# A change to a kernel

A Trainium2 kernel in Tile for eight cores. Each change is traced through the code before it is run; then its result is given, and at the end why.

## The inputs

From the reference program:

~~~python
kernel_name = 'mk_vit_tower_cls_d1_tok_img1024_r4_cc322e'
~~~

The reference program's inputs, by name, type and shape, before any split over the cores:

~~~text
x: bfloat16 [8, 256, 256, 1]
cls_tok: bfloat16 [1, 1, 256]
L0_tok_Wa: bfloat16 [1024, 1]
L0_tok_ba: bfloat16 [1]
L0_tok_Wd1: bfloat16 [3072, 3]
L0_tok_bd1: bfloat16 [3]
L0_tok_Wd2: bfloat16 [12288, 3]
L0_tok_bd2: bfloat16 [3]
L0_tok_Wd3: bfloat16 [49152, 3]
L0_tok_bd3: bfloat16 [3]
L0_attn_proj: bfloat16 [16, 16, 64]
L0_attn_w_qkv: bfloat16 [768, 256]
L0_attn_w_out: bfloat16 [256, 256]
L0_attn_b_out: bfloat16 [256]
L0_attn_gamma: bfloat16 [256]
L0_attn_beta: bfloat16 [256]
L0_attn_w1: bfloat16 [1024, 256]
L0_attn_b1: bfloat16 [1024]
L0_attn_w2: bfloat16 [256, 1024]
L0_attn_b2: bfloat16 [256]
L0_ffn_rw1: bfloat16 [256, 1024]
L0_ffn_rb1: bfloat16 [1024]
L0_ffn_rw2: bfloat16 [1024, 8]
L0_ffn_rb2: bfloat16 [8]
L0_ffn_w1: bfloat16 [8, 256, 1024]
L0_ffn_b1: bfloat16 [8, 1024]
L0_ffn_w2: bfloat16 [8, 1024, 256]
L0_ffn_b2: bfloat16 [8, 256]
~~~

## The kernel

This version passes the check below. Parts that the changes do not touch are left out, as marked.

~~~python
import ml_dtypes
import numpy as np
import concourse.bass as bass
from concourse import mybir
from concourse.libnrt import ArmIdentity
from concourse.replica_groups import get_dma_mask_from_physical
BF = mybir.dt.bfloat16
F32 = mybir.dt.float32
I32 = mybir.dt.int32
AF = mybir.ActivationFunctionType
OP = mybir.AluOpType
AX = mybir.AxisListType
N = 257
def input_shard_spec():
    return {"x": (("core_a", "core_b", "hbm"), None, None, None)}
def _consts():
    def filt(n):
        w = 128 // n
        lo = np.zeros((n, 128)); hi = np.zeros((n, 128))
# ... lines 20 to 28 left out
    lo = np.zeros((128, 256)); hi = np.zeros((128, 256))
# ... lines 30 to 45 left out
    eye = np.eye(128)
# ... lines 47 to 56 left out
    row0 = np.zeros((128, 128))
    row0[0] = 1
# ... lines 59 to 61 left out
def kernel(tc, ins, outs):
# ... lines 63 to 65 left out
    with ExitStack() as es:
        sb = es.enter_context(tc.sbuf_pool(name="sb", bufs=1))
        wk = es.enter_context(tc.sbuf_pool(name="wk", bufs=2))
        _body(tc, nc, ins, out, sb, wk, packs)
from contextlib import ExitStack
def _body(tc, nc, ins, out, sb, wk, packs):
    V, S, P, T, D = nc.vector, nc.scalar, nc.gpsimd, nc.tensor, nc.sync
    def mm(o, l, r, start=True, stop=True):
        return T.matmul(o, l, r, start=start, stop=stop)
    def psA(name):
        return ps.tile([128, 2, 512], F32, name=name, tag="A", bufs=2)
    def psB(name, dt=F32, n=512):
        return ps.tile([128, n], dt, name=name, tag="B", bufs=4)
# ... lines 79 to 82 left out
    def zeros(name, shape, val=0.0, pool=None):
        t = (pool or sb).tile(shape, BF, name=name)
        V.memset(t[:], val)
        return t
    ps_cm = tc.psum_pool(name="ps", bufs=1)
    sa_cm = tc.sbuf_pool(name="sa", bufs=1)
    sa = sa_cm.__enter__()
    ps = ps_cm.__enter__()
    with tc.manual_schedule(engines={mybir.EngineType.PE, mybir.EngineType.Activation, mybir.EngineType.DVE, mybir.EngineType.Pool, mybir.EngineType.SP}):
        E = mybir.EngineType
        wz = zeros("wz", [128, 128])
        brow = zeros("brow", [128, 3, 3])
# ... lines 95 to 106 left out
        clsc = sb.tile([128, 2], BF, name="clsc")
        with nc.allow_non_contiguous_dma("tiny bias rows"):
            P.dma_start(out=brow[0:1, 0, :], in_=ins["L0_tok_bd3"][:].unsqueeze(0))
            P.dma_start(out=brow[0:1, 1, :], in_=ins["L0_tok_bd2"][:].unsqueeze(0))
            P.dma_start(out=brow[64:65, 1, :], in_=ins["L0_tok_bd1"][:].unsqueeze(0))
            P.dma_start(out=brow[64:65, 2, 0:1], in_=ins["L0_tok_ba"][:].unsqueeze(0))
        P.dma_start(out=sta[64:96], in_=ins["L0_tok_Wa"][:, :].rearrange("(i j) o -> i (j o)", i=32))
        with nc.allow_non_contiguous_dma("cls column"):
            P.dma_start(out=clsc[:], in_=ins["cls_tok"][:, :, :].rearrange("a b (r c) -> c (a b r)", c=128))
# ... lines 116 to 119 left out
        vr = zeros("vr", [128, 128])
# ... lines 121 to 130 left out
        br = sb.tile([128, 256], BF, name="br")
        mb2 = sb.tile([128, 256], BF, name="mb2")
        b1r = sb.tile([128, 1024], BF, name="b1r")
        def small_loads2():
            P.memset(rb2[:], 0.0)
            P.memset(br[:], 0.0)
            P.memset(mb2[:], 0.0)
            P.memset(b1r[:], 0.0)
            with nc.allow_non_contiguous_dma("small router weights"):
                P.dma_start(out=rw2[:], in_=ins["L0_ffn_rw2"][:, :].rearrange("(t p) c -> p t c", p=128))
                P.dma_start(out=rb2[0:1], in_=ins["L0_ffn_rb2"][:].unsqueeze(0))
            P.dma_start(out=mb2[0:8], in_=ins["L0_ffn_b2"][:, :])
            P.dma_start(out=b1r[0:8], in_=ins["L0_ffn_b1"][:, :])
# ... lines 144 to 152 stand in the diff
                r.append(t[:, o:o + w])
                o += w
            return r
        ones, half, bo, lev = split(cb, (128, 128, 128, 128))
        eye, pm, kvm, ones256 = split(cm, (128, 8, 64, 128))
        il1, ig1, ilo, ihi = split(ci, (256,) * 4)
        icl1, iclo, Cm = split(cj, (256, 256, 512))
        Cm = Cm.rearrange("p (t c) -> p t c", t=2)
        tri, row0 = split(cd, (128, 128))
        eps5 = sb.tile([128, 1], F32, name="eps5")
        V.memset(eps5[:], 1e-5)
# ... lines 164 to 170 stand in the diff
        V.memset(msk9[:, :, 0:1], 0.0)
        eone = sb.tile([128, 8, N], BF, name="eone")
        kon = sb.tile([1, 5], I32, name="kon")
        for i_, v_ in enumerate((1, 2, 3, 8, 512)):
            V.memset(kon[:, i_:i_ + 1], v_)
        DD = zeros("DD", [96, 4, 96], pool=sa)
        pr2 = zeros("pr2", [96, 3, 3, 64], pool=sa)
        pra = zeros("pra", [96, 3, 32], pool=sa)
        kct = zeros("kct", [128, 128])
        def dum(n):
            wps = psB("wps")
            wps = wps[:, 0:128]
            for _ in range(n):
                mm(wps, wz[:], wz[:])
        dum(20)
# ... lines 186 to 188 left out
        for ct in range(2):
            u = psB("u")
# ... lines 191 to 199 left out
            else:
                S.copy(U[:, ct], u[:, 0:448])
        for c in range(2):
            S.copy(W3[:, c], wd3[:, :, :, c])
        V.tensor_copy(W3[:, 2], wd3[:, :, :, 2])
        for c in range(3):
            P.tensor_copy(W2[:, c], st[:, :, :, c])
        dum(4)
        c1p = psB("c1p")
        c1v = c1p[:, 0:512].rearrange("p (s t j) -> p s t j", s=4, t=2)
        dp = psB("dp")
        dv2 = dp[:, 0:384].rearrange("p (a s j) -> p s a j", a=2, s=2)
        c1w = c1p[:, 0:512].rearrange("p (a s t j) -> p s a t j", a=2, s=2, t=2)
        for ct in range(2):
            mm(c1w[:, 0, :, ct, :], U[:, ct, 128:256], F[:, 0:128].rearrange("p (g j) -> p g j", g=2))
            mm(c1v[:, 1, ct, :], U[:, ct, 0:128], F[:, 64:128])
        for ct in range(2):
            for c0, n, f0 in ((ct * 32, 32, 128), (64 + ct * 16, 16, 224)):
                mm(dv2[0:96, 0, :, c0:c0 + n], U[:, ct, 256:352], F[:, f0:f0 + 2 * n].rearrange("p (g j) -> p g j", g=2))
                mm(dv2[0:96, 1, :, c0:c0 + n], U[:, ct, 352:448], F[:, f0 + n:f0 + 3 * n].rearrange("p (g j) -> p g j", g=2))
        C1 = sa.tile([128, 3, 128], BF, name="C1")
        S.copy(C1[:].rearrange("p s j -> p (s j)"), c1p[:, 0:384])
        dpv = dp[:, 0:384].rearrange("p (s j) -> p s j", s=4)
        S.copy(DD[64:96, :, 64:96], dpv[64:96, :, 64:96])
        S.copy(DD[0:64, 0:3, 0:64], dpv[0:64, 0:3, 0:64])
        pr1 = sa.tile([128, 3, 384], BF, name="pr1")
        def pr2b():
            V.tensor_tensor(pr2[64:96, :, :, 0:32], W2[64:96, :, :, 0:32], DD[64:96, 0:3, 64:96].unsqueeze(1).to_broadcast([32, 3, 3, 32]), OP.mult)
        P.tensor_tensor(pra[64:96, 0], sta[64:96], DD[64:96, 3, 64:96], OP.mult)
        V.tensor_tensor(pr1[:], W3[:].rearrange("p c s j -> p c (s j)"),
                        C1[:].rearrange("p s j -> p (s j)").unsqueeze(1).to_broadcast([128, 3, 384]), OP.mult)
        V.tensor_tensor(pr2[0:64], W2[0:64], DD[0:64, 0:3, 0:64].unsqueeze(1).to_broadcast([64, 3, 3, 64]), OP.mult)
        pr2b()
        a1 = psB("a1")
        ab = psA("ab")
        b1 = psB("b1")
# ... lines 236 to 242 left out
        lgp = psB("lgp")
# ... lines 244 to 271 left out
        def cp(eng, dst, src):
            if eng == "S":
                S.copy(dst, src)
            else:
                V.tensor_copy(dst, src)
# ... lines 277 to 299 left out
        def w1prep(it, g, eng):
# ... lines 301 to 303 left out
            cp(eng, w1t[:, it, g * 512:(g + 1) * 512], pt[:])
        dum(4)
        lgt = sb.tile([128, 3, 3], F32, name="lgt")
        V.tensor_reduce(lgt[:], lgv, AX.X, OP.add)
# ... lines 308 to 310 left out
        V.tensor_tensor(ex[:], lgt[:], mx[:].unsqueeze(2).to_broadcast([128, 3, 3]), OP.subtract)
        S.activation(ex[:], ex[:], AF.Exp)
        fp = psA("fp")
        for ct in range(2):
            mm(fp[:, ct], wqkv[:, 2, ct * 128:(ct + 1) * 128], pbd[:, 0].rearrange("p h f -> p (h f)"))
        S.copy(wf[:, 0, 0:512], fp[:, 0])
        sm = sb.tile([128, 3], F32, name="sm")
        V.tensor_reduce(sm[:], ex[:], AX.X, OP.add)
        V.reciprocal(sm[:], sm[:])
        ww = sb.tile([128, 3, 3], F32, name="ww")
        V.tensor_tensor(ww[:], ex[:], sm[:].unsqueeze(2).to_broadcast([128, 3, 3]), OP.mult)
# ... lines 322 to 328 left out
        S.activation(tv1[:], ab[:, 0, 0:256], AF.Copy, scale=ww[:, 0, 1:2])
        V.tensor_scalar(tl1[:], a1[:, 0:256], ww[:, 0, 0:1], None, OP.mult)
        S.activation(tv2[:], ab[0:96, 1, 0:256], AF.Copy, scale=ww[0:96, 1, 1:2])
        V.scalar_tensor_tensor(th1[:], a1[:, 256:512], ww[:, 0, 2:3], tv1[:], OP.mult, OP.add)
        S.activation(ta2[:], ab[0:96, 1, 256:512], AF.Copy, scale=ww[0:96, 2, 0:1])
        V.scalar_tensor_tensor(th2[:], b1[0:96, 256:512], ww[0:96, 1, 2:3], tv2[:], OP.mult, OP.add)
        V.scalar_tensor_tensor(tl2[:], b1[0:96, 0:256], ww[0:96, 1, 0:1], ta2[:], OP.mult, OP.add)
        S.copy(wf[:, 1, 0:512], fp[:, 1])
        fold(1, 0, "S")
        fold(1, 1, "V")
        dum(6)
        xc0 = psA("xc0")
        cs = [slice(0, 128), slice(128, 256)]
        for ct in range(2):
            for kt in range(2):
                mm(xc0[:, ct, 256:257], Cm[:, kt, cs[ct]], clsc[:, kt:kt + 1], start=(kt == 0), stop=(kt == 1))
        for ct in range(2):
            mm(xc0[:, ct, 0:256], icl1[:, cs[ct]], tl1[:], stop=False)
            mm(xc0[:, ct, 0:256], ig1[:, cs[ct]], th1[:], start=False, stop=False)
        for ct in range(2):
            mm(xc0[:, ct, 0:256], ihi[0:96, cs[ct]], th2[:], start=False, stop=False)
            mm(xc0[:, ct, 0:256], iclo[0:96, cs[ct]], tl2[:], start=False, stop=True)
        H = [(0, 128), (128, 129)]
        def mmh(o, lh, y, h_, start=False, stop=False):
            c0, n = H[h_]
            for kt in range(2):
                mm(o[:, c0:c0 + n], lh(kt), y[h_][:, kt], start=(start and kt == 0), stop=(stop and kt == 1))
        def norm(xc, name, fill=lambda: None, pre=lambda: None, post=lambda: None):
            y = [sb.tile([128, 2, n], BF, name=f"{name}{h_}") for h_, (_, n) in enumerate(H)]
            sqs = []
            for c0, n in H:
                sq = wk.tile([128, 2, 129], BF, name=name + "sq", tag="sq", bufs=4)
                S.activation(sq[:, :, 0:n], xc[:, :, c0:c0 + n], AF.Square)
                sqs.append(sq)
            pre()
            one = name == "y1"
            vs = [psB(name + "var") for _ in range(1 if one else 2)]
            var = [vs[0][:, 0:128], vs[0][:, 128:N]] if one else [vs[0][:, 0:128], vs[1][:, 0:129]]
            for v_, sq, (c0, n) in zip(var, sqs, H):
                for kt in range(2):
                    mm(v_, ones256, sq[:, kt, 0:n], start=(kt == 0), stop=(kt == 1))
            fill()
            rs = [wk.tile([128, N], F32, name=name + "rs", tag="rs", bufs=4) for _ in vs]
            for r_, v_, n in zip(rs, [vs[0][:, 0:N]] if one else var, (N,) if one else (128, 129)):
                if name in ("x0", "y1"):
                    S.activation(r_[:, 0:n], v_, AF.Ln, bias=eps5[:])
                    S.activation(r_[:, 0:n], r_[:, 0:n], AF.Exp, scale=-0.5)
                else:
                    S.activation(r_[:, 0:n], v_, AF.Abs_reciprocal_sqrt, bias=eps5[:])
            for i, (c0, n) in enumerate(H):
                r_ = rs[0][:, c0:c0 + n] if one else rs[i][:, 0:n]
                V.tensor_tensor(y[i][:], xc[:, :, c0:c0 + n], r_.unsqueeze(1).to_broadcast([128, 2, n]), OP.mult)
# ... lines 381 to 387 stand in the diff
            pvs.append(trans(4))
            dum(14)
        def post0():
            for dst, pv in zip((wq, wv), pvs):
                S.copy(dst[:].rearrange("p t c -> p (t c)"), pv[:])
        def pre0():
            w1prep(0, 0, "V")
            w1prep(1, 0, "V")
        x0 = norm(xc0, "x0", fill0, pre0, post0)
        V.tensor_copy(xcb[:], xc0[:, :, 0:N])
# ... lines 398 to 400 left out
        def elu1(dst, src, m):
            S.activation(m, src, AF.Exp)
            V.tensor_scalar(m, m, 1.0, None, OP.min)
            pend.append((dst, src, m))
            if len(pend) > 1:
                flush()
        def flush():
            dst, src, m = pend.pop(0)
            V.scalar_tensor_tensor(dst, src, 1.0, m, OP.add, OP.max)
        def key(t, g):
            kp = psB("kp")
            m = wk.tile([128, 2, N], BF, name="em", tag="em", bufs=4)
            mf = m[:].rearrange("p a n -> p (a n)")[:, 0:512]
            for kt in range(2):
                mm(kp[:], x0[t][:, kt, 0:128], wf[:, kt, g * 512:(g + 1) * 512], start=(kt == 0), stop=(kt == 1))
# ... lines 416 to 419 left out
        kcv = psB("kcv")
        for p in range(8):
            for kt in range(2):
                mm(kcv[:, 256 + p:257 + p], wf[:, kt, p * 128:(p + 1) * 128], x0[1][:, kt, 128:129], start=(kt == 0), stop=(kt == 1))
        for kt in range(2):
            mm(kcv[:, 0:256], x0[1][:, kt, 128:129].to_broadcast([128, 128]), wv[:, kt], start=(kt == 0), stop=(kt == 1))
# ... lines 426 to 429 left out
        V.scalar_tensor_tensor(kc[:], kcv[:, 256:264], 1.0, kcm[:], OP.add, OP.max)
        V.tensor_tensor(vcm[:, :, 0:32], kcv[:, 0:256].rearrange("p (h d) -> p h d", d=32), eye[:, 0:8].unsqueeze(2).to_broadcast([128, 8, 32]), OP.mult)
        key(1, 0)
        qpr = psA("qpr")
        for ct in range(2):
            for h_ in range(2):
                mmh(qpr[:, ct], lambda kt: wq[:, kt, cs[ct]], x0, h_, True, True)
        S.copy(qT[:], qpr[:, :, 0:N])
        key(1, 1)
        vv = psA("vv")
        for t in range(2):
            for kt in range(2):
                mm(vv[:, 0, t * 256:t * 256 + 256], x0[t][:, kt, 0:128], wv[:, kt], start=(kt == 0), stop=(kt == 1))
        for t in range(2):
            S.copy(va[t][:, :, 0:32], vv[:, 0, t * 256:t * 256 + 256].rearrange("p (h d) -> p h d", d=32))
        def query(p2):
# ... lines 446 to 449 left out
            m = wk.tile([128, 2, N], BF, name="em", tag="em", bufs=4)
# ... lines 451 to 453 left out
        kcq = psB("kcq", BF, 128)
        T.transpose(kcq[0:8, :], kc[:], eye)
        query(1)
        S.copy(kct[0:8], kcq[0:8])
# ... lines 458 to 460 left out
        kvp = psB("kvp")
# ... lines 462 to 468 left out
        V.tensor_tensor(kvb[:], kvv, kvm.unsqueeze(1).to_broadcast([128, 8, 64]), OP.mult)
        query(2)
        query(3)
        def attend(h_):
            d_, n_ = psB("den"), psB("num")
            for o_, c0 in ((d_, 32), (n_, 0)):
                for j in range(4):
                    r = slice(32 * j, 32 * j + 32)
                    mm(o_[r, 0:N], kvb[:, 4 * h_ + j, c0:c0 + 32], qf[h_][:, j])
            return d_, n_
        zs = [wk.tile([128, N], F32, name="z", tag="z", bufs=2) for _ in range(2)]
        def recip(i, d_):
            S.activation(zs[i][:], d_[:, 0:N], AF.Ln, bias=eps8[:])
            S.activation(zs[i][:], zs[i][:], AF.Exp, scale=-1.0)
        woc = sa.tile([128, 2, 256], BF, name="woc")
        pw = psB("pw")
        pwv = pw[:].rearrange("p (t c) -> p t c", t=2)
        for it in range(2):
            for ot in range(2):
                mm(pwv[:, it], wo[:, ot, it * 128:(it + 1) * 128], Cm[:, ot], start=(ot == 0), stop=(ot == 1))
        S.copy(woc[:].rearrange("p t c -> p (t c)"), pw[:])
        bcp = psB("bcp")
# ... lines 491 to 497 stand in the diff
        for it in range(2):
            P.tensor_scalar(w1g[:, it], w1t[:, it], vc[:, 8 + it:9 + it], 1.0, OP.mult, OP.mult)
        Cg = sb.tile([128, 2, 256], BF, name="Cg")
        dg = sb.tile([128, 2, 128], BF, name="dg")
        for kt in range(2):
            P.tensor_scalar(Cg[:, kt], Cm[:, kt], vc[:, 8 + kt:9 + kt], 1.0, OP.mult, OP.mult)
        for kt in range(2):
            P.tensor_scalar(dg[:, kt], eye, vc[:, 8 + kt:9 + kt], 1.0, OP.mult, OP.mult)
        w2c = sa.tile([128, 8, 256], BF, name="w2c")
        def w2mm(pt, g):
            for t in range(2):
                for ot in range(2):
                    mm(pt[:, t * 256:(t + 1) * 256], w2[:, ot, (g * 2 + t) * 128:(g * 2 + t + 1) * 128], Cm[:, ot], start=(ot == 0), stop=(ot == 1))
        def w2cp(pt, g):
            V.tensor_copy(w2c[:, g * 2:g * 2 + 2].rearrange("p t c -> p (t c)"), pt)
        dn1 = attend(1)
        at = [sa.tile([128, N], BF, name=f"at{t}") for t in range(2)]
        recip(1, dn1[0])
        for ct, n_ in enumerate((dn0[1], dn1[1])):
# ... lines 517 to 523 stand in the diff
        for m_ in range(8):
            for kt in range(2):
                mm(b1p[:, m_:m_ + 1], w1t[:, kt, m_ * 128:(m_ + 1) * 128], vb[:, 2 + kt:3 + kt], start=(kt == 0), stop=(kt == 1))
        for kt in range(2):
            for ct in range(2):
                mm(xc1[:, ct, 0:N], woc[:, kt, cs[ct]], at[kt][:], start=False, stop=(kt == 1))
        b1c = sb.tile([128, 8], F32, name="b1c")
        V.tensor_tensor(b1c[:], b1p[:, 0:8], vc[:, 10:18], OP.add)
        pt2 = []
        def pre1():
            p_ = psB("pt2")
            w2mm(p_, 0)
            w2cp(p_[:], 0)
        def fill1():
            p_ = psB("pt2")
            w2mm(p_, 1)
            pt2.append(p_)
            p_ = psA("pt3")
            w2mm(p_[:, 0], 2)
            w2mm(p_[:, 1], 3)
            pt2.append(p_)
            dum(2)
        y1 = norm(xc1, "y1", fill1, pre1)
# ... lines 547 to 551 left out
        xc2 = psA("xc2")
        gps = []
        def gpm(ms):
            gps.extend(psB("gp") for _ in ms)
            for h_ in range(2):
                for m_ in ms:
                    mmh(gps[m_], lambda kt: w1g[:, kt, m_ * 128:(m_ + 1) * 128], y1, h_, True, True)
            for m_ in ms:
                gelu(m_, gps[m_])
        def gelu(m_, gp):
            S.activation(gl[:, m_], gp[:, 0:N], AF.Gelu, bias=b1c[:, m_:m_ + 1])
        def xc2m(k):
# ... lines 564 to 570 stand in the diff
                mmh(xc2[:, ct], lambda kt: Cg[:, kt, cs[ct]], y1, h_)
        for m_ in range(4, 8):
            gpm((m_,))
            xc2m(m_ - 4)
        S.preload_act_table_set("abs_reciprocal_sqrt_and_small")
        for k in range(4, 8):
            xc2m(k)
        y2 = norm(xc2, "y2", lambda: dum(4), lambda: dum(4))
# ... lines 579 to 585 stand in the diff
        kregs = []
        for en in (E.PE, E.Activation, E.DVE):
# ... lines 588 to 601 stand in the diff
        rlt = (rl[:, 0, 0:8], rl[:, 1, 0:8], rl[:, 0, 8:16])
        def lhs(src, k, t):
            return src[:, k, t * 128:t * 128 + 128] if t < 2 else src[:, k, 256:257].to_broadcast([128, 128])
        def lhs3(ct, t):
            return x3[t][:, ct, 0:128] if t < 2 else x3[1][:, ct, 128:129].to_broadcast([128, 128])
        for t in range(2):
            mm(rlt[t], ones, rb2[:], stop=False)
        def logits(k):
            for t in range(2):
                mm(rlt[t], lhs(rt_, k, t), rw2[:, k], start=False, stop=(k == 7))
        for mp in range(4):
            gp = psM("gp")
            for h_ in range(2):
                for i in range(2):
                    m_ = mp * 2 + i
                    mmh(gp[:, i], lambda kt: rw1[:, kt, m_ * 128:(m_ + 1) * 128], x3, h_, True, True)
            for i in range(2):
                m_ = mp * 2 + i
                S.activation(rt_[:, m_], gp[:, i, 0:N], AF.Silu, bias=vc[:, 18 + m_:19 + m_])
            if mp == 1:
                xp = psM("xp")
                for t in range(2):
                    for ct in range(2):
                        mm(xp[:, t, ct * 128:(ct + 1) * 128], lhs3(ct, t), eye)
                V.tensor_copy(x3t[:, 0:2], xp[:, :, 0:256])
            if mp == 2:
                xp = psM("xp")
                for ct in range(2):
                    mm(xp[:, 0, ct * 128:(ct + 1) * 128], lhs3(ct, 2), eye)
                V.tensor_copy(x3t[:, 2], xp[:, 0, 0:256])
            if mp > 0:
                logits(mp * 2 - 2)
                logits(mp * 2 - 1)
# ... lines 635 to 639 left out
        m8 = sm.tile([128, 3, 8], F32, name="m8")
        for t in range(3):
            V.max(out=m8[:, t], in_=rlt[t])
        for t in range(2):
            V.tensor_scalar(sel9[:, t, 1:9], rlt[t], m8[:, t, 1:2], None, OP.is_ge)
        V.tensor_scalar(sel9[:, 2, 1:9], rlt[2], m8[:, 2, 1:2], e01[:, 0:1], OP.is_ge, OP.mult)
        exc = sm.tile([128, 3, 9], BF, name="exc")
        V.tensor_tensor_scan(exc[:].rearrange("p t e -> p (t e)"), msk9[:].rearrange("p t e -> p (t e)"),
                             sel9[:].rearrange("p t e -> p (t e)"), 0.0, OP.mult, OP.add)
# ... lines 649 to 671 stand in the diff
        mm(rkr[:, 0], tri, se, stop=False)
        mm(rkr[:, 1], tri, se, start=False, stop=False)
        for t in range(3):
            mm(rkf[:, 56:64], ones, se[:, t], start=False, stop=False)
        for r in range(2):
            mm(rkr[:, r, 1:3], ones, se[:, 0].unsqueeze(1).to_broadcast([128, 2, 8]), start=False, stop=False)
            mm(rkr[:, r, 2], ones, se[:, 1], start=False, stop=False)
        for t in range(3):
            mm(rkf[:, 48:56], ones, exc[:, t, 0:8], start=False, stop=False)
# ... lines 681 to 742 stand in the diff
            q = sm.tile([128, 3, 8], F32, name="q")
            s1 = sm.tile([128, 3], F32, name="s1")
            V.tensor_tensor(q[:], lgs[:], m8[:, :, 0:1].to_broadcast([128, 3, 8]), OP.is_ge)
            V.tensor_tensor(q[:], q[:], slot[:], OP.mult)
            V.tensor_reduce(s1[:], q[:], AX.X, OP.max)
            V.tensor_tensor(s1[:], s1[:], s8[:, :, 0], OP.is_equal)
            V.tensor_scalar(s1[:], s1[:], -0.5, None, OP.add)
# ... lines 750 to 836 stand in the diff
            me = arm.logical % 8
            to = home[arm.logical - me]
            if me:
                mask = get_dma_mask_from_physical(arm.pa.phys, to.phys)
                for g_, m_, r_ in zip(gath, mine, cx.sems):
                    cx.remote_dma(g_[:, me - 1], m_[:], remote_sem=r_, pid=to.pnc, routing_id=to.rid, dma_engine_mask=mask)
            else:
                cx.wait_entry_barrier(synchronizes=[])
                total = sum(get_dma_mask_from_physical(home[arm.logical + r].phys, to.phys).bit_count() for r in range(1, 8))
                for g_, r_ in zip(gath, cx.sems):
                    cx.wait_inc(r_, total, acquire=[g_[:]])
    rows = (slice(1, 129), slice(129, 257), slice(0, 1))
    for t in range(3):
        S.dma_start(out=out[0, rows[t], :], in_=mine[t][:])
    for t in range(3):
        D.dma_start(out=out[1:8, rows[t], :].rearrange("b p c -> p b c"), in_=gath[t][:])
    es.close()
~~~

## The check

Each version is built for the chip and then run in the instruction-level simulator with its race detector on. The run must end, and the outputs must be finite and agree with the reference within bounds. A version can fail by a data race, a semaphore race, a deadlock, NaN or inf, wrong values, a read of memory that it has not written, or a refusal by the build. The simulator fills memory that was never written with NaN and refuses most reads of bytes that still belong to an earlier tile. Tile gives a tile its slot at its first write; tiles of one tag take their slots in the order in which the code first writes them, while other ready work may be reordered; a deadlock over slots is found when the kernel is built. The race detector takes semaphore waits and drains, with what follows from them, as order. Queue order serves between TensorE's matmuls and transposes, except in the row-tile case below; on another engine it does not order a compute instruction's write after an earlier compute instruction's read, whatever the distance. It also counts as data races, when nothing orders them, two engines on one PSUM bank and 32-partition quadrant, reads included; two matmuls from different row tiles of one tiling mode into one bank and quadrant; and two Pool instructions in which different Q7 cores both read or both write the same 16 partitions, the cores being counted from each operand's start partition. A wait on an engine's compute instruction covers its earlier compute instructions. Most reads of SBUF or PSUM bytes last written under another tensor's name are refused, padding included.

## Change 1, to the kernel above

~~~diff
--- before.py
+++ after.py
@@ -144,9 +144,11 @@
             P.dma_start(out=br[0:1], in_=ins["L0_attn_beta"][:].unsqueeze(0))
         cd = load(D, "cd", [128, 256], packs[5][:, :])
         mw1, mw2 = [], []
-        for e in range(8):
+        EO = (1, 2, 3, 4, 5, 6, 7, 0)
+        for e in EO:
             mw1.append(load(D, f"mw1_{e}", [128, 2, 1024], ins["L0_ffn_w1"][e, :, :].rearrange("(t p) c -> p t c", p=128)))
             mw2.append(load(D, f"mw2_{e}", [128, 8, 256], ins["L0_ffn_w2"][e, :, :].rearrange("(t p) c -> p t c", p=128)))
+        mw1, mw2 = mw1[-1:] + mw1[:-1], mw2[-1:] + mw2[:-1]
         def split(t, widths):
             o, r = 0, []
             for w in widths:
@@ -164,7 +166,7 @@
         eps8 = sb.tile([128, 1], F32, name="eps8")
         V.memset(eps8[:], 1e-8)
         es = ExitStack()
-        iota = sb.tile([128, 2 * N], F32, name="iota")
+        iota = sb.tile([128, 2 * N], mybir.dt.float16, name="iota")
         e01 = sb.tile([128, 1], F32, name="e01")
         sel9 = zeros("sel9", [128, 3, 9])
         msk9 = zeros("msk9", [128, 3, 9], 1.0)
@@ -381,7 +383,7 @@
             post()
             return y
         xcb = sb.tile([128, 2, N], BF, name="xcb")
-        bct = sb.tile([4, 256], BF, name="bct")
+        bct = zeros("bct", [128, 256])
         pvs = []
         def fill0():
             pvs.append(trans(0))
@@ -491,7 +493,7 @@
         vb2 = vb[:, 0:8].rearrange("p (a k) -> p k a", k=2)
         for kt in range(2):
             mm(bcp[0:4, 0:256], vb2[:, kt], Cm[:, kt], start=(kt == 0), stop=(kt == 1))
-        S.copy(bct[:], bcp[0:4, 0:256])
+        S.copy(bct[0:4], bcp[0:4, 0:256])
         dn0 = attend(0)
         recip(0, dn0[0])
         flush()
@@ -517,7 +519,7 @@
             V.tensor_tensor(at[ct][:], n_[:, 0:N], zs[ct][:], OP.mult)
         xc1 = psA("xc1")
         for ct in range(2):
-            mm(xc1[:, ct, 0:N], bct[:, cs[ct]], eone[0:4, 0], stop=False)
+            mm(xc1[:, ct, 0:N], bct[:, cs[ct]], eone[:, 0], stop=False)
             for h_, (c0, n) in enumerate(H):
                 mm(xc1[:, ct, c0:c0 + n], eye, x0[h_][:, ct], start=False, stop=False)
         b1p = psB("b1p")
@@ -564,7 +566,7 @@
             for ct in range(2):
                 mm(xc2[:, ct, 0:N], w2c[:, k, cs[ct]], gl[:, k], start=False, stop=(k == 7))
         for ct in range(2):
-            mm(xc2[:, ct, 0:N], bct[:, cs[ct]], eone[0:4, 3], stop=False)
+            mm(xc2[:, ct, 0:N], bct[:, cs[ct]], eone[:, 3], stop=False)
         gpm(range(4))
         for ct in range(2):
             for h_ in range(2):
@@ -579,7 +581,7 @@
         xc3 = psA("xc3")
         for ct in range(2):
             mm(xc3[:, ct, 0:N], eye, xcb[:, ct], stop=False)
-            mm(xc3[:, ct, 0:N], bct[:, cs[ct]], eone[0:4, 1], start=False, stop=False)
+            mm(xc3[:, ct, 0:N], bct[:, cs[ct]], eone[:, 1], start=False, stop=False)
         for h_ in range(2):
             for ct in range(2):
                 mmh(xc3[:, ct], lambda kt: Cg[:, kt, cs[ct]], y2, h_, stop=(h_ == 1))
@@ -588,14 +590,27 @@
             _, kv_ = nc.values_load_multi_w_load_instructions(kon[0:1, 0:5], engines=[en], min_val=1, max_val=512, skip_runtime_bounds_check_because="constants")
             kregs.append(dict(zip((1, 2, 3, 8, 512), kv_)))
         kP, kA, kV = kregs
-        x3 = norm(xc3, "x3", lambda: dum(4), lambda: dum(4))
+        bc_ = []
+        def fill3():
+            p_ = psB("bcq")
+            for m_ in range(8):
+                mm(p_[:, m_ * 8:m_ * 8 + 8], b1r[:, m_ * 128:(m_ + 1) * 128], eye[:, 0:8])
+            for ct in range(2):
+                mm(p_[:, 64 + ct * 8:72 + ct * 8], mb2[:, cs[ct]], eye[:, 0:8])
+            bc_.append(p_)
+        x3 = norm(xc3, "x3", fill3, lambda: dum(4))
+        bex = sb.tile([128, 10, 8], F32, name="bex")
+        V.tensor_copy(bex[:].rearrange("p m e -> p (m e)"), bc_[0][:, 0:80])
         S.preload_act_table_set("silu_and_others")
         ps_cm.__exit__(None, None, None)
         sa_cm.__exit__(None, None, None)
         sm = es.enter_context(tc.sbuf_pool(name="sm", bufs=1))
-        ps2 = es.enter_context(tc.psum_pool(name="ps2", bufs=1))
+        ps2_cm = tc.psum_pool(name="ps2", bufs=1)
+        ps2 = ps2_cm.__enter__()
         def psM(name):
             return ps2.tile([128, 2, 512], F32, name=name, tag="M", bufs=3)
+        def psE(name):
+            return ps3.tile([128, 2, 512], F32, name=name, tag="E", bufs=4)
         x3t = sm.tile([128, 3, 256], BF, name="x3t")
         rt_ = sm.tile([128, 8, N], BF, name="rt_")
         rl = ps2.tile([128, 2, 512], F32, name="rl", tag="Y", bufs=1)
@@ -649,23 +664,22 @@
         lgs = sm.tile([128, 3, 8], F32, name="lgs")
         for t in range(3):
             S.copy(lgs[:, t], rlt[t])
-        fA, fB = psM("fA"), psM("fB")
-        fin = ((fA[:, 0, 0:256], 128, slice(0, 128)), (fA[:, 1, 0:256], 128, slice(128, 256)), (fB[0:1, 0, 0:256], 1, slice(256, 257)))
+        fA, rk = psM("fA"), psM("rk")
+        fin = ((fA[:, 0, 0:256], 128, slice(0, 128)), (fA[:, 1, 0:256], 128, slice(128, 256)))
         res = [sm.tile([n, 256], F32, name=f"res{t}") for t, (_, n, _) in enumerate(fin)]
         def residual(t):
             o_, n, tk = fin[t]
-            mm(o_, row0[:, 0:n], br[:], stop=False)
+            mm(o_, row0, br[:], stop=False)
             if t < 2:
                 mm(o_, tl1[:, tk], il1, start=False, stop=False)
                 mm(o_, th1[:, tk], ig1, start=False, stop=False)
                 mm(o_, tl2[:, tk], ilo[0:96], start=False, stop=False)
                 mm(o_, th2[:, tk], ihi[0:96], start=False, stop=False)
             for ct in range(2):
-                mm(o_[:, cs[ct]], y2[min(t, 1)][:, ct, (0 if t < 2 else 128):(128 if t < 2 else 129)], dg[:, ct], start=False, stop=(t < 2 and ct == 1))
+                mm(o_[:, cs[ct]], y2[t][:, ct, 0:128] if t < 2 else y2[1][:, ct, 128:129].to_broadcast([128, 128]), dg[:, ct], start=False, stop=(t < 2 and ct == 1))
                 if t == 2:
-                    mm(o_[:, cs[ct]], clsc[:, ct:ct + 1], eye, start=False, stop=(ct == 1))
+                    mm(o_[:, cs[ct]], clsc[:, ct:ct + 1].to_broadcast([128, 128]), eye, start=False, stop=False)
         residual(0)
-        rk = psM("rk")
         rkf = rk[:, 0, :]
         se = sel9[:, :, 1:9]
         rkr = rkf[:, 0:48].rearrange("p (r t e) -> p r t e", r=2, t=3)
@@ -681,62 +695,65 @@
         for t in range(3):
             mm(rkf[:, 24:48].rearrange("p (r e) -> p r e", r=3), ones, exc[:, t, 0:8].unsqueeze(1).to_broadcast([128, 3, 8]), start=False, stop=(t == 2))
         residual(1)
-        residual(2)
-        cnt = sm.tile([1, 16], I32, name="cnt")
-        V.tensor_scalar(cnt[:, 0:8], rkf[0:1, 56:64], 1.0, float(N), OP.max, OP.min)
-        V.tensor_scalar(cnt[:, 8:16], rkf[0:1, 48:56], float(2 * N), None, OP.min)
-        th = sm.tile([128, 3], F32, name="th")
-        V.tensor_tensor(th[:], m8[:, :, 0], m8[:, :, 1], OP.subtract)
-        S.activation(th[:], th[:], AF.Tanh, scale=0.5)
-        def res_out(t):
-            S.copy(res[t][:], fin[t][0])
-        res_out(0)
-        res_out(1)
-        res_out(2)
+        cnt = sm.tile([1, 17], I32, name="cnt")
+        V.tensor_scalar(cnt[:, 1:9], rkf[0:1, 56:64], 32.0, float(N), OP.max, OP.min)
         rkl = sm.tile([128, 3, 8], F32, name="rkl")
         V.tensor_tensor(rkl[:], rkr[:, 0], se, OP.mult)
-        slot = sm.tile([128, 3, 8], F32, name="slot")
-        V.tensor_tensor(slot[:], rkr[:, 1], se, OP.mult)
+        V.tensor_scalar(cnt[:, 9:17], rkf[0:1, 48:56], float(2 * N), None, OP.min)
+        V.tensor_scalar(cnt[:, 0:1], rkf[0:1, 56:57], 1.0, float(N), OP.max, OP.min)
         why = "token counts and offsets of a one-hot table, clamped to the buffer"
-        _, pn = nc.values_load_multi_w_load_instructions(cnt[0:1, 0:8], engines=[E.PE], min_val=1, max_val=N, skip_runtime_bounds_check_because=why)
-        _, an = nc.values_load_multi_w_load_instructions(cnt[0:1, 0:8], engines=[E.Activation], min_val=1, max_val=N, skip_runtime_bounds_check_because=why)
+        def regs_of(en, lo, hi):
+            return nc.values_load_multi_w_load_instructions(cnt[0:1, lo:hi], engines=[en], min_val=0 if hi > 9 else 1, max_val=2 * N if hi > 9 else N, skip_runtime_bounds_check_because=why)[1]
         def shapes(eng, k, table):
             regs = [eng.shape_register(i) for i in range(len(table))]
             full = [tuple(sh) + ((k[1], k[1]),) * (4 - len(sh)) for sh in table]
             for i in range(0, len(table), 4):
                 eng.move_shape(regs[i:i + 4], full[i:i + 4])
             return regs
+        pn = regs_of(E.PE, 1, 9)
         rP = shapes(T, kP, [[(kP[1], pn[e])] for e in range(8)])
-        rA = shapes(S, kA, [[(kA[1], an[e])] for e in range(8)] + [[(kA[1], an[e]), (kA[512], kA[2])] for e in range(8)])
+        an = regs_of(E.Activation, 0, 9)
+        rA = shapes(S, kA, [[(kA[1], an[1 + e]), (kA[512], kA[2])] for e in range(8)] + [[(kA[1], an[0]), (kA[512], kA[2])]])
         vn = []
         def load_v():
-            _, vn_ = nc.values_load_multi_w_load_instructions(cnt[0:1, 0:16], engines=[E.DVE], min_val=0, max_val=2 * N, skip_runtime_bounds_check_because=why)
-            vn.extend(vn_)
+            vn.extend(regs_of(E.DVE, 1, 17))
             return shapes(V, kV, [[(kV[1], vn[e])] for e in range(8)])
+        def res_out(t):
+            S.copy(res[t][:], fin[t][0])
+        for t in range(2):
+            res_out(t)
         pe = [sm.tile([128, 3, 512], BF, name=f"pe{i}") for i in range(3)]
-        def onehot(e):
-            p_ = pe[e % 3]
+        def onehot(i):
+            e = EO[i]
+            p_ = pe[i % 3]
             for t in range(3):
                 V.tensor_scalar(p_[:, t, 0:N].shape_from_register(rV[e]), iota[:, 0:N].shape_from_register(rV[e]), rkl[:, t, e:e + 1], None, OP.is_equal)
         xg = [sm.tile([128, 2, 512], BF, name=f"xg{i}") for i in range(2)]
         yb = sm.tile([128, 2, 3 * N], BF, name="yb")
-        Y = ps2.tile([128, 2, 512], F32, name="Y", tag="Y", bufs=1)
-        def gather(e):
-            g = psM("g")
+        def gather(i):
+            e = EO[i]
+            g = psE("g")
             for ct in range(2):
                 for t in range(3):
-                    mm(g[:, ct, 0:N].shape_from_register(rP[e]), x3t[:, t, cs[ct]], pe[e % 3][:, t, 0:N].shape_from_register(rP[e]), start=(t == 0), stop=(t == 2))
-            S.activation(xg[e % 2][:, :, 0:N].shape_from_register(rA[8 + e]), g[:, :, 0:N].shape_from_register(rA[8 + e]), AF.Copy)
+                    mm(g[:, ct, 0:N].shape_from_register(rP[e]), x3t[:, t, cs[ct]], pe[i % 3][:, t, 0:N].shape_from_register(rP[e]), start=(t == 0), stop=(t == 2))
+            S.activation(xg[i % 2][:, :, 0:N].shape_from_register(rA[e]), g[:, :, 0:N].shape_from_register(rA[e]), AF.Copy)
         for t in range(3):
-            V.tensor_scalar(pe[0][:, t, 0:N], iota[:, 0:N], rkl[:, t, 0:1], None, OP.is_equal)
+            V.tensor_scalar(pe[0][:, t, 0:N], iota[:, 0:N], rkl[:, t, EO[0]:EO[0] + 1], None, OP.is_equal)
         rV = load_v()
+        ps2_cm.__exit__(None, None, None)
+        ps3 = es.enter_context(tc.psum_pool(name="ps3", bufs=1))
         gather(0)
         onehot(1)
+        slot = sm.tile([128, 3, 8], F32, name="slot")
+        V.tensor_tensor(slot[:], rkr[:, 1], se, OP.mult)
+        th = sm.tile([128, 3], F32, name="th")
+        V.tensor_tensor(th[:], m8[:, :, 0], m8[:, :, 1], OP.subtract)
+        eye0 = sm.tile([128, 128], BF, name="eye0")
+        has0 = sm.tile([128, 1], F32, name="has0")
+        V.tensor_scalar(has0[:], rkf[:, 56:57], 1.0, None, OP.min)
         s8 = sm.tile([128, 3, 8], F32, name="s8")
         wab = sm.tile([128, 2, 3], F32, name="wab")
-        pg = sm.tile([128, 6, 2 * N], BF, name="pg")
-        dgw = sm.tile([128, 2, 2, 128], BF, name="dgw")
-        wcl = sm.tile([128, 2], BF, name="wcl")
+        pg = [[sm.tile([128, 2 * N], BF, name=f"pg{t}{i}") for i in range(2)] for t in range(3)]
         for t in range(3):
             V.max(out=s8[:, t], in_=slot[:, t])
         def weights():
@@ -750,87 +767,118 @@
             V.tensor_tensor(s1[:], s1[:], th[:], OP.mult)
             V.tensor_scalar(wab[:, 0], s1[:], 0.5, None, OP.add)
             V.tensor_scalar(wab[:, 1], s1[:], -1.0, 0.5, OP.mult, OP.add)
-        def cls_scalars():
-            pass
         def slots():
-            for t in range(3):
-                for i in range(2):
-                    (P if t == 2 or i else V).tensor_scalar(pg[:, t * 2 + i], iota[:], s8[:, t, i:i + 1], None, OP.is_equal)
-            for t in range(2):
-                for i in range(2):
-                    V.tensor_scalar(dgw[:, t, i], eye, wab[:, i, t:t + 1], None, OP.mult)
-            V.tensor_copy(wcl[:], wab[:, :, 2])
+            V.tensor_scalar(eye0[:], eye, has0[:], None, OP.mult)
+            for t in (2, 0, 1):
+                V.tensor_scalar(pg[t][0][:], iota[:], s8[:, t, 0:1], wab[:, 0, t:t + 1], OP.is_equal, OP.mult)
+                (V if t == 2 else P).tensor_scalar(pg[t][1][:], iota[:], s8[:, t, 1:2], wab[:, 1, t:t + 1], OP.is_equal, OP.mult)
+        def slots2(t):
+            V.tensor_tensor(pg[t][0][:], pg[t][0][:], pg[t][1][:], OP.add)
         CH = [(i * 103, min(103, 2 * N - i * 103)) for i in range(5)]
         ST = sm.tile([128, 5, N], BF, name="ST")
         def scatter_rows(i, eng):
             c0, n = CH[i]
-            st_ = psM("st_")
+            st_ = psE("st_")
             for t in range(2):
-                for j in range(2):
-                    mm(st_[0:n, 0, t * 128:(t + 1) * 128], pg[:, t * 2 + j, c0:c0 + n], dgw[:, t, j], start=(j == 0), stop=(j == 1))
-            for j in range(2):
-                mm(st_[0:n, 0, 256:257], pg[:, 4 + j, c0:c0 + n], wcl[:, j:j + 1], start=(j == 0), stop=(j == 1))
+                mm(st_[0:n, 0, t * 128:(t + 1) * 128], pg[t][0][:, c0:c0 + n], eye)
+            mm(st_[0:n, 0, 256:257], pg[2][0][:, c0:c0 + n], eye[:, 0:1])
             cp(eng, ST[0:n, i], st_[0:n, 0, 0:N])
         ystage = [sm.tile([128, 2, 512], BF, name=f"ystage{i}") for i in range(2)]
         for y_ in ystage:
             P.memset(y_[:, :, 0:N], 0.0)
+        NB = 4
+        rA1 = None
         hh = [sm.tile([128, 8, 512], BF, name=f"hh{i}") for i in range(2)]
-        def first(e):
+        y0 = sm.tile([128, 2, 512], BF, name="y0")
+        P.memset(y0[:, :, 0:309], 0.0)
+        P.memset(yb[:, :, 0:515], 0.0)
+        def first(i):
+            e, h_ = EO[i], hh[i % 2]
             for mp in range(4):
-                g = psM("g1")
-                for i in range(2):
-                    m_ = mp * 2 + i
-                    o_ = g[:, i, 0:N].shape_from_register(rP[e])
-                    mm(o_, b1r[:, m_ * 128:(m_ + 1) * 128], eone[:, e, 0:N].shape_from_register(rP[e]), stop=False)
+                g = psE("g1")
+                for j in range(2):
+                    m_ = mp * 2 + j
+                    o_ = g[:, j, 0:N].shape_from_register(rP[e])
+                    if mp < NB:
+                        mm(o_, b1r[:, m_ * 128:(m_ + 1) * 128], eone[:, e, 0:N].shape_from_register(rP[e]), stop=False)
                     for kt in range(2):
-                        mm(o_, mw1[e][:, kt, m_ * 128:(m_ + 1) * 128], xg[e % 2][:, kt, 0:N].shape_from_register(rP[e]), start=False, stop=(kt == 1))
-                S.activation(hh[e % 2][:, mp * 2:mp * 2 + 2, 0:N].shape_from_register(rA[8 + e]), g[:, :, 0:N].shape_from_register(rA[8 + e]), AF.Silu)
-        def second(e):
-            for ct in range(2):
-                mm(Y[:, ct, 0:N].shape_from_register(rP[e]), mb2[:, cs[ct]], eone[:, e, 0:N].shape_from_register(rP[e]), stop=False)
+                        mm(o_, mw1[e][:, kt, m_ * 128:(m_ + 1) * 128], xg[i % 2][:, kt, 0:N].shape_from_register(rP[e]), start=(mp >= NB and kt == 0), stop=(kt == 1))
+                    if mp >= NB:
+                        S.activation(h_[:, m_, 0:N].shape_from_register(rA1[e]), g[:, j, 0:N].shape_from_register(rA1[e]), AF.Silu, bias=bex[:, m_, e:e + 1])
+                if mp < NB:
+                    S.activation(h_[:, mp * 2:mp * 2 + 2, 0:N].shape_from_register(rA[e]), g[:, :, 0:N].shape_from_register(rA[e]), AF.Silu)
+        def second(i):
+            e, h_ = EO[i], hh[i % 2]
+            Y = psE("Y")
+            for ct in range(2):
+                o_ = Y[:, ct, 0:N].shape_from_register(rP[e])
+                if e == 0:
+                    mm(o_, mb2[:, cs[ct]], eone[:, e, 0:N].shape_from_register(rP[e]), stop=False)
                 for k in range(8):
-                    mm(Y[:, ct, 0:N].shape_from_register(rP[e]), mw2[e][:, k, cs[ct]], hh[e % 2][:, k, 0:N].shape_from_register(rP[e]), start=False, stop=(k == 7))
-            yst = ystage[e % 2]
-            S.activation(yst[:, :, 0:N].shape_from_register(rA[8 + e]), Y[:, :, 0:N].shape_from_register(rA[8 + e]), AF.Copy)
-            V.tensor_copy(yb[:, :, bass.ds(vn[8 + e], N)], yst[:, :, 0:N])
-        first(0)
+                    mm(o_, mw2[e][:, k, cs[ct]], h_[:, k, 0:N].shape_from_register(rP[e]), start=(e > 0 and k == 0), stop=(k == 7))
+            if e == 0:
+                S.activation(y0[:, :, 0:N].shape_from_register(rA[8]), Y[:, :, 0:N].shape_from_register(rA[8]), AF.Copy)
+                return
+            yst = ystage[i % 2]
+            S.activation(yst[:, :, 0:N].shape_from_register(rA[e]), Y[:, :, 0:N].shape_from_register(rA[e]), AF.Copy)
+            for ct in range(2):
+                V.tensor_scalar(yb[:, ct, bass.ds(vn[8 + e], N)], yst[:, ct, 0:N], bex[:, 8 + ct, e:e + 1], None, OP.add)
         gather(1)
         onehot(2)
+        S.activation(th[:], th[:], AF.Tanh, scale=0.5)
+        first(0)
         weights()
         slots()
-        for e in range(8):
-            if e < 7:
-                first(e + 1)
-            if e < 5:
-                onehot(e + 3)
-            if e < 6:
-                gather(e + 2)
-            if 1 <= e < 6:
-                scatter_rows(e - 1, "V")
-            second(e)
+        for i in range(8):
+            if i < 7:
+                first(i + 1)
+            if i < 5:
+                onehot(i + 3)
+            if i < 6:
+                gather(i + 2)
+            if i == 2:
+                for t in (2, 0, 1):
+                    slots2(t)
+            if 3 <= i < 7:
+                scatter_rows(i - 3, "V")
+            if i == 6:
+                scatter_rows(4, "V")
+            second(i)
         for g_ in gath:
             P.memset(g_[:], 0.0)
-        fA, fB = psM("fA"), psM("fB")
-        ys = sm.tile([128, 5, 256], BF, name="ys")
-        ys2 = sm.tile([128, 2, 256], BF, name="ys2")
-        yp0 = psM("yp0")
-        yp1 = ps2.tile([128, 2, 512], F32, name="yp1", tag="Y", bufs=1)
-        dsts = (yp0[:, 0, 0:256], yp0[:, 0, 256:512], yp1[:, 0, 0:256], yp1[:, 0, 256:512], yp0[:, 1, 0:256])
-        for i in (0, 1, 4, 2, 3):
+        ypa, ypb, ypc = (psE(f"yp{i}") for i in range(3))
+        fY = psE("fY")
+        dsts = (ypa[:, 0, 0:256], ypb[:, 0, 0:256], ypa[:, 1, 0:256], ypc[:, 0, 0:256], ypc[:, 0, 256:512])
+        ysp = sm.tile([128, 2, 256], BF, name="ysp")
+        ys1 = sm.tile([128, 256], BF, name="ys1")
+        ysq = sm.tile([128, 2, 256], BF, name="ysq")
+        ys = (ysp[:, 0], ys1[:], ysp[:, 1], ysq[:, 0], ysq[:, 1])
+        for i in (3, 4, 0, 1, 2):
             c0, n = CH[i]
             for ct in range(2):
-                mm(dsts[i][0:n, cs[ct]], yb[:, ct, c0:c0 + n], eye)
-        S.copy(ys[0:103, 0:2].rearrange("p a c -> p (a c)"), yp0[0:103, 0])
-        S.copy(ys[0:102, 4], dsts[4][0:102])
-        V.tensor_copy(ys2[0:103].rearrange("p a c -> p (a c)"), yp1[0:103, 0])
-        fin = ((fA[:, 0, 0:256], 128, slice(0, 128)), (fB[:, 0, 0:256], 128, slice(128, 256)), (fB[0:1, 1, 0:256], 1, slice(256, 257)))
-        for t, (o_, n, tk) in enumerate(fin):
-            for i in (0, 1, 4, 2, 3):
-                m_ = CH[i][1]
-                mm(o_, ST[0:m_, i, tk], ys2[0:m_, i - 2] if i in (2, 3) else ys[0:m_, i], start=(i == 0), stop=(i == 3))
+                mm(dsts[i][0:103, cs[ct]], yb[:, ct, c0:c0 + 103], eye, start=(ct == 0 and i != 4), stop=(ct == 1 and i > 3))
+        V.tensor_copy(ysq[0:103].rearrange("p a c -> p (a c)"), ypc[0:103, 0])
+        fin = ((ypc[:, 1, 0:256], 128, slice(0, 128)), (fY[:, 0, 0:256], 128, slice(128, 256)), None)
+        for i in (0, 2, 1):
+            c0, n = CH[i]
+            for ct in range(2):
+                mm(dsts[i][0:n, cs[ct]], y0[:, ct, c0:c0 + n], eye0[:], start=False, stop=(ct == 1))
+        S.copy(ysp[0:103], ypa[0:103, :, 0:256])
+        V.tensor_copy(ys1[0:103], ypb[0:103, 0, 0:256])
+        def comb(t, i):
+            o_, n, tk = fin[t]
+            mm(o_, ST[0:CH[i][1], i, tk] if t < 2 else ST[0:CH[i][1], i, tk].to_broadcast([CH[i][1], 128]), ys[i][0:CH[i][1]], start=(i == 3 and t < 2), stop=(i == 1))
+        for t in range(3):
+            if t == 2:
+                fZ = psE("fZ")
+                fin = fin[:2] + ((fZ[:, 0, 0:256], 128, slice(256, 257)),)
+                residual(2)
+            for i in (3, 4, 0, 2, 1):
+                comb(t, i)
         mine = [sm.tile([128 if t < 2 else 1, 256], BF, name=f"mine{t}") for t in range(3)]
-        for t in range(3):
+        for t in range(2):
             V.tensor_tensor(mine[t][:], fin[t][0], res[t][:], OP.add)
+        S.copy(mine[2][:], fin[2][0][0:1])
     home = {a.logical: a.pa for a in (ArmIdentity(k, n=128) for k in range(128))}
     with tc.collective(replica_groups=[list(range(8))], shared_outs=[g_[:] for g_ in gath], sems=3) as cx:
         for arm in tc.SwitchCoreId([mybir.EngineType.Pool], n=128):
~~~

### Trace

1. The hunks in order.
   - Expert weights load as 1..7, 0, and the lists are then rotated.
   - `iota` becomes fp16.
   - `bct` becomes a zeroed [128, 256] tile. Three matmuls take `eone` on all partitions.
   - `fill3` puts biases into a tag B tile, copied into `bex`.
   - `ps2` is closed early. `ps3` has tag E, four buffers of two banks.
   - `rk` follows `fA`, and `residual(2)` moves to the end.
   - `cnt` gets 17 columns. `rA` has nine shapes.
   - `slot` and `has0` read `rk` after `ps2` closes.
   - `pg` becomes six weighted tiles. `y0` and `eye0` are new.
   - The final combination is rewritten over `ypa`, `ypb`, `ypc`, `fY`, `fZ`.

2. Weight order. `mw1` is appended as experts [1,2,3,4,5,6,7,0]. `mw1[-1:] + mw1[:-1]` gives [0,1,...,7], so `mw1[e]` is right.

3. `bct`. Rows 4..127 are memset by `zeros`, then `S.copy(bct[0:4], ...)` fills four. `eone` over 128 partitions is already an operand of `first`, with 128 rows of `b1r`. Zero stationary rows add nothing. The lines filling `eone` are left out.

4. `iota` in fp16. The values number 514, and fp16 is exact on integers to 2048. Comparison goes through fp32 on VectorE. The filling line is left out, so its acceptance of fp16 is not visible.

5. `fill3`. Eight matmuls write columns 0..63 and two write 64..79, each with start and stop. The Trainium skill's PSUM page says a start clears bits and not data, so earlier columns keep their values. `b1r` rows 0..7 times `eye[:, 0:8]` gives column e = bias of expert e. B tiles near it are `wps`, two `var` and `bcq`: four slots. `V.tensor_copy(bex...)` reads 80 written columns before `ps_cm.__exit__`.

6. Registers. `cnt[1:9]` holds counts clamped to 32..257, `cnt[9:17]` offsets, `cnt[0]` the exact count of expert 0, at least 1. PE takes 1:9; ACT takes 0:9, so `an[1 + e]` is expert e and `an[0]` the exact one. DVE takes 1:17, so `vn[8 + e]` is `cnt[9 + e]`. The nine `rA` shapes move in groups 4, 4, 1; slices of both lists agree in length.

7. Padding to 32 columns: does it spoil a neighbour? Expert e writes N columns at its offset into `yb`, in order 1..7, so each later expert overwrites the excess. Expert 0 does not enter `yb`; its columns there stay zero from `P.memset(yb[:, :, 0:515], 0.0)`. `y0` is zeroed over 0:309 and written only for `rA[8]`, the exact count. At count 0 column 0 is written, and `eye0 = eye * has0` is zero then. Offset 514 plus 257 is 771, the width of `yb`.

8. Loop, first trip i=0: `first(1)`, `onehot(3)` into `pe[0]` after `gather(0)` has read it, `gather(2)` into `xg[0]` after `first(0)`, then `second(0)`, which uses expert 1. Middle trip i=3: `scatter_rows(0)`, with `pg` summed at i=2. At i=6 chunks 3 and 4 are scattered. Last trip i=7: only `second(7)`, expert 0, which copies to `y0` and returns. For every expert `pe`, `g`, `xg`, `hh` and `Y` use the same count for write and read, so no unwritten column is read. `yst` is wholly memset first.

9. Slots in the loop. Every E tile is evacuated by S or V before later ones in PE order need it. V's `onehot(i+3)` waits only for `gather(i)`, earlier on PE. No cycle appears.

10. Does the early exit of `ps2` break the reads of `rk`? In the code `gather(0)` first writes E0; then come V's `V.tensor_tensor(slot[:], rkr[:, 1], se, OP.mult)` and `has0`. `rl` takes Y; the M tiles run gp, gp, xp, gp, xp, gp, `fA`, `rk`, so if the three buffers are taken in turn, `fA` lands in M0 and `rk` in M1. If M lies at banks 0-5, `rk` is then in banks 2-3, which E1 (`gather(1)`) covers. If Y lies first, `rk` is then in 4-5, which E2 (`first(0)`) covers. Either way, with the buffers taken in turn, E0 misses it, and the two reads precede both writers in the code.

11. Is that order enforced? `gather(1)` waits on V for `onehot(1)`, which comes before the `slot` read, so data alone does not order the read. The order must come from the release of `ps2`, of which `rk` is a tile. A release depends on all accessors of its tile, including these two reads, so a tile over those banks waits for V. Even if `gather(0)` waited too, V's `onehot(1)`, `slot` and `has0` need nothing from it, so no deadlock follows. Whether an access after pool exit is refused by the builder is not shown; this remains the main uncertainty.

12. `pg`. `tensor_scalar` takes two [128,1] fp32 scalars, the same dtype, as VectorE requires. Pool ops touch only SBUF, starting at partition 0. `slots2` adds in place at identical addresses. The weights now sit in `pg`, so `eye` replaces the weighted diagonal. For the class token `eye[:, 0:1]` picks partition 0, the only selected row because of `e01`.

13. `scatter_rows`: three matmuls, columns 0:128, 128:256 and 256:257, each start and stop, with no accumulation to lose. V copies 257 written columns.

14. Combination flags. i=3, ct=0 starts and clears `ypc` bank 0; ct=1 and both halves of i=4 find clear bits and overwrite, in the same bank with no second start. For i=0,1,2 ct=0 starts, ct=1 overwrites, in three different banks. The `y0` matmuls then find bits set and add. M=103 covers all four quadrants. Chunk 4 reads `yb` to column 515, memset; its row 102 is copied but `comb` takes only 102 rows.

15. Banks. V reads `ypc` bank 0 and `comb(0)` writes `ypc[:, 1]`, the tile's second bank, so not the same bank. S reads both banks of `ypa`, whose matmuls are finished.

16. `fZ` is the fifth E tile. It gets a slot freed by `ypa` or `ypb`, whose copies to `ysp` and `ys1` the earlier `comb` matmuls already need. Those copies need only matmuls earlier on PE, so no cycle closes.

17. `residual(2)` starts the `fZ` bank with a 256-column matmul. The later ones, with broadcast stationary operands, add on the same 128 partitions, and `comb(2, i)` never starts (`t < 2` is false). Row 0 gets bias, normed term, class token and experts once. `res` now has two entries, used for t<2; `mine[2]` is a copy of row 0. Correct.

18. SBUF. `iota` loses 1028 bytes, `dgw` 1024, `res2` 1024 and the `ys` tiles 1024; `y0` adds 2048, `eye0` 256, `bex` 320. There is no net growth.

19. Weighing. The arithmetic, flags and slot order close. The riskiest new access is V's read of `rkr[:, 1]` after `ps2_cm.__exit__`; what closes it is the release of `ps2` with `rk`, which depends on every accessor. A refusal or a race there, or a refusal of the fp16 fill, would be the ways to fail. The forecast is a pass, with moderate confidence.

Verdict before the run: it passes the check (chance of passing: 62 in 100).

### Result

The version passed the check.

## Why change 1 passed

A near version read memory that it had not written, or went out of bounds:

~~~text
concourse.bass_interp.WorkerFailure: Worker process crashed during simulation: 1 (exit code 1), 2 (exit code 1), 3 (exit code 1), 4 (exit code 1), 5 (exit code 1), 6 (exit code 1), 7 (exit code 1), 8 (exit code 1)
Worker 1 raised RuntimeError: Attempt to read data for sbuf tensor y0_1227 (id: 176) accessed memory that's potentially conflicting with
- qT_493 (line 419, id: 103)
(The other workers' errors are in this exception's `raised`, and on stderr.)
~~~

From that version to this one (the hunks that bear on the fault; 16 others are left out):

~~~diff
--- before.py
+++ after.py
@@ -791,10 +791,10 @@
         hh = [sm.tile([128, 8, 512], BF, name=f"hh{i}") for i in range(2)]
         y0 = sm.tile([128, 2, 512], BF, name="y0")
-        P.memset(y0[:, :, 0:N], 0.0)
-        P.memset(yb[:, :, 0:N], 0.0)
+        P.memset(y0[:, :, 0:309], 0.0)
+        P.memset(yb[:, :, 0:515], 0.0)
         def first(i):
             e, h_ = EO[i], hh[i % 2]
             for mp in range(4):
-                g = psM("g1")
+                g = psE("g1")
                 for j in range(2):
                     m_ = mp * 2 + j
@@ -835,41 +837,47 @@
             if i < 6:
                 gather(i + 2)
-            if i == 1:
+            if i == 2:
                 for t in (2, 0, 1):
                     slots2(t)
-            if 2 <= i < 7:
-                scatter_rows(i - 2, "V")
+            if 3 <= i < 7:
+                scatter_rows(i - 3, "V")
+            if i == 6:
+                scatter_rows(4, "V")
             second(i)
         for g_ in gath:
             P.memset(g_[:], 0.0)
-        ypa, ypb, ypc = psM("ypa"), psM("ypb"), psM("ypc")
-        fY = ps2.tile([128, 2, 512], F32, name="fY", tag="Y", bufs=1)
+        ypa, ypb, ypc = (psE(f"yp{i}") for i in range(3))
+        fY = psE("fY")
         dsts = (ypa[:, 0, 0:256], ypb[:, 0, 0:256], ypa[:, 1, 0:256], ypc[:, 0, 0:256], ypc[:, 0, 256:512])
-        ysp = [sm.tile([128, 256], BF, name=f"ys{i}") for i in range(3)]
+        ysp = sm.tile([128, 2, 256], BF, name="ysp")
+        ys1 = sm.tile([128, 256], BF, name="ys1")
         ysq = sm.tile([128, 2, 256], BF, name="ysq")
-        ys = [t_[:] for t_ in ysp] + [ysq[:, 0], ysq[:, 1]]
+        ys = (ysp[:, 0], ys1[:], ysp[:, 1], ysq[:, 0], ysq[:, 1])
         for i in (3, 4, 0, 1, 2):
             c0, n = CH[i]
             for ct in range(2):
-                mm(dsts[i][0:n, cs[ct]], yb[:, ct, c0:c0 + n], eye, start=(ct == 0 and i != 4) , stop=(ct == 1 and i > 3))
+                mm(dsts[i][0:103, cs[ct]], yb[:, ct, c0:c0 + 103], eye, start=(ct == 0 and i != 4), stop=(ct == 1 and i > 3))
         V.tensor_copy(ysq[0:103].rearrange("p a c -> p (a c)"), ypc[0:103, 0])
-        fin = ((ypc[:, 1, 0:256], 128, slice(0, 128)), (fY[:, 0, 0:256], 128, slice(128, 256)), (fY[0:1, 1, 0:256], 1, slice(256, 257)))
-        for i in (0, 1, 2):
+        fin = ((ypc[:, 1, 0:256], 128, slice(0, 128)), (fY[:, 0, 0:256], 128, slice(128, 256)), None)
+        for i in (0, 2, 1):
             c0, n = CH[i]
             for ct in range(2):
                 mm(dsts[i][0:n, cs[ct]], y0[:, ct, c0:c0 + n], eye0[:], start=False, stop=(ct == 1))
-            cp("V" if i == 1 else "S", ys[i][0:n], dsts[i][0:n])
+        S.copy(ysp[0:103], ypa[0:103, :, 0:256])
+        V.tensor_copy(ys1[0:103], ypb[0:103, 0, 0:256])
         def comb(t, i):
             o_, n, tk = fin[t]
-            mm(o_, ST[0:CH[i][1], i, tk], ys[i][0:CH[i][1]], start=(i == 3), stop=(i == 2))
+            mm(o_, ST[0:CH[i][1], i, tk] if t < 2 else ST[0:CH[i][1], i, tk].to_broadcast([CH[i][1], 128]), ys[i][0:CH[i][1]], start=(i == 3 and t < 2), stop=(i == 1))
         for t in range(3):
-            comb(t, 3)
-            comb(t, 4)
-        for t in range(3):
-            for i in (0, 1, 2):
+            if t == 2:
+                fZ = psE("fZ")
+                fin = fin[:2] + ((fZ[:, 0, 0:256], 128, slice(256, 257)),)
+                residual(2)
+            for i in (3, 4, 0, 2, 1):
                 comb(t, i)
         mine = [sm.tile([128 if t < 2 else 1, 256], BF, name=f"mine{t}") for t in range(3)]
-        for t in range(3):
+        for t in range(2):
             V.tensor_tensor(mine[t][:], fin[t][0], res[t][:], OP.add)
+        S.copy(mine[2][:], fin[2][0][0:1])
     home = {a.logical: a.pa for a in (ArmIdentity(k, n=128) for k in range(128))}
     with tc.collective(replica_groups=[list(range(8))], shared_outs=[g_[:] for g_ in gath], sems=3) as cx:
~~~

The most exposed new access is the matmul that reads `y0` in whole chunks, `y0[:, ct, c0:c0 + n]` for `i in (0, 2, 1)`. `CH[2]` begins at 206 and has 103 columns, so the reads end at 309. The only other writer of `y0` is the `S.activation` under `e == 0`. It is shaped by `rA[8]`, the exact count of expert 0, at most N = 257. Columns 257 to 308 (52 per `ct`) therefore get their bytes from nowhere but the memset. `P.memset(y0[:, :, 0:309], 0.0)` covers exactly the read range.

The near version had `P.memset(y0[:, :, 0:N], 0.0)` with the same 103-column read of chunk 2, so those 52 columns were never written under the name `y0`. Its message names `y0` and bytes still marked for `qT`, likely an earlier tile on the same SBUF bytes. All eight workers failed.

The deciding rule is the check's: most reads of SBUF or PSUM bytes last written under another tensor's name are refused, this matmul's read of `y0` among them. In the same hunk `P.memset(yb[:, :, 0:515], 0.0)` reaches the end of chunk 4 as now read, 412 + 103 = 515.

On a chip. No chip run of this version is shown, and a pass in the simulator leaves that open.

The trace in hindsight. Step 7 came nearest: it gives "`y0` is zeroed over 0:309" but never sets that beside the read's end, 206 + 103 = 309; only `yb`'s end was matched, in step 14. Step 19 ranked the `rk` read first, which the near run does not bear on.

Step 8 is false in "use the same count for write and read". For expert 0, `Y` is written through `rP[0]` (at least 32) and read through `rA[8]` (at least 1). `pe[0]` is first written over all 257 columns and read through `rP[1]`. The writes cover the reads. Its "`yst` is wholly memset first" is also too wide: `P.memset(y_[:, :, 0:N], 0.0)` reaches 257 of the 512 columns, which are all that `second` reads.

Steps 3 and 4 rested on left-out fill lines, and step 11 on a guess about pool release. The pass settles the early exit of `ps2` and the fp16 fill for the simulator.

To carry over. When a tile filled to a register count is later read in fixed chunks, compute the last chunk's end and check that a memset reaches it: here 309, past N = 257.
